# A change to a kernel

A Trainium2 kernel in Tile. Each change is traced through the code before it is run; then its result is given, and at the end why.

## The inputs

The reference program's inputs, by name, type and shape:

~~~text
L0_attn_x: float32 [16, 256, 128]
L0_attn_W_in: float32 [128, 256]
L0_attn_conv_x_w: float32 [4, 1, 128]
L0_attn_conv_x_b: float32 [128]
L0_attn_conv_z_w: float32 [4, 1, 128]
L0_attn_conv_z_b: float32 [128]
L0_attn_W_xdbl: float32 [128, 96]
L0_attn_W_dt: float32 [64, 128]
L0_attn_inv_dt: float32 [128]
L0_attn_D: float32 [128]
L0_attn_W_out: float32 [256, 128]
L0_attn_b_out: float32 [128]
L0_ffn_Wqkv: float32 [6, 128, 3072]
L0_ffn_q_scale: float32 [6, 64]
L0_ffn_k_scale: float32 [6, 64]
L0_ffn_Wo: float32 [6, 1024, 128]
L0_ffn_ln_g: float32 [6, 128]
L0_ffn_ln_b: float32 [6, 128]
L0_ffn_W1: float32 [6, 128, 682]
L0_ffn_b1: float32 [6, 682]
L0_ffn_W2: float32 [6, 341, 128]
L0_ffn_b2: float32 [6, 128]
~~~

## The kernel

This version passes the check below. Lines that stand in the diff are not repeated here, as marked.

~~~python
from contextlib import ExitStack
import concourse.bass as bass
import concourse.tile as tile
from concourse import mybir
from concourse._compat import with_exitstack
# ... lines 6 to 11 stand in the diff
B, L, DM = 16, 256, 128
NT = B * L
DEPTH = 6
H, DH, W = 16, 64, 32
NP = H // 2
DI = 341
CH = [(0, 128), (128, 128), (256, DI - 256)]
NS, DTR = 16, 64
# ... lines 20 to 25 stand in the diff
    PSUM = bass.MemoryType.PSUM
    const = ctx.enter_context(tc.tile_pool(name="const", bufs=1))
    wts = ctx.enter_context(tc.tile_pool(name="wts", bufs=1))
# ... lines 29 to 56 stand in the diff
    rot = const.tile([128, NB, 4, DH], FP, name="rot")
    nc.gpsimd.dma_start(out=rot, in_=a["rot"])
    lnp = const.tile([128, 2, DEPTH], FP, name="lnp")
    nc.gpsimd.dma_start(out=lnp, in_=a["ln"])
    b1 = const.tile([128, DEPTH, 6], FP, name="b1")
    nc.gpsimd.dma_start(out=b1, in_=a["b1"])
    b2 = const.tile([128, DEPTH], FP, name="b2")
    nc.gpsimd.dma_start(out=b2, in_=a["b2"])
    w_in = const.tile([128, 2 * DM], FP, name="w_in")
    nc.gpsimd.dma_start(out=w_in, in_=a["W_in"])
    w_xd = const.tile([128, DTR + 2 * NS], FP, name="w_xd")
    nc.gpsimd.dma_start(out=w_xd, in_=a["W_xdbl"])
    w_dt = const.tile([DTR, DM], FP, name="w_dt")
    nc.gpsimd.dma_start(out=w_dt, in_=a["W_dt"])
    w_out = const.tile([128, 2, DM], FP, name="w_out")
    nc.gpsimd.dma_start(out=w_out, in_=a["W_out"].rearrange("(c p) m -> p c m", p=128))
    mp = const.tile([128, 13], FP, name="mp")
    nc.gpsimd.dma_start(out=mp, in_=a["mp"])
    wqkv_of, wo_of, ffw_of, tab_of = {}, {}, {}, {}
    def load_wqkv(layer, i):
        w = wts.tile([128, H * DH], FP, name=f"wqkv{i}")
# ... lines 78 to 84 stand in the diff
        w1 = wts.tile([128, 2 * DI], FP, name="w1")
        nc.sync.dma_start(out=w1, in_=a["W1"][layer])
        w2 = wts.tile([128, 3, DM], FP, name="w2")
        for c, (c0, n) in enumerate(CH):
            nc.sync.dma_start(out=w2[0:n, c, :], in_=a["W2"][layer, c0 : c0 + n, :])
        ffw_of[layer] = w1, w2
    def load_tab(layer):
        qks = wts.tile([128, 4 * DH], FP, name="qks", bufs=2)
        nc.gpsimd.dma_start(out=qks, in_=a["qks"][layer].partition_broadcast(128))
        tab = wts.tile([128, NB, 4 * DH], FP, name="tab", bufs=2)
        nc.vector.tensor_tensor(
            tab,
            rot.rearrange("p n f d -> p n (f d)"),
            qks.unsqueeze(1).to_broadcast([128, NB, 4 * DH]),
# ... lines 99 to 253 stand in the diff
        nc.scalar.activation(
            xn, pt, AF.Identity,
            bias=lnp[:, 1, layer : layer + 1], scale=lnp[:, 0, layer : layer + 1],
# ... lines 257 to 265 stand in the diff
                    w1[:, i * DI + c0 : i * DI + c0 + n],
                    xn,
                    start=True,
                    stop=True,
                )
            gl = ff.tile([128, G], FP, name="gl", bufs=2)
            nc.scalar.activation(
                gl[0:n], ph[0:n, G : 2 * G], AF.Gelu, bias=b1[0:n, layer, 3 + c : 4 + c]
            )
            nc.vector.scalar_tensor_tensor(
                u[0:n, c, :],
                ph[0:n, 0:G],
                b1[0:n, layer, c : c + 1],
                gl[0:n],
                ALU.add,
                ALU.mult,
            )
        yield
        yield
        po = bank("po")
        for c, (c0, n) in enumerate(CH):
            nc.tensor.matmul(po, w2[0:n, c, :], u[0:n, c, :], start=(c == 0), stop=(c == 2))
        for hh, o in halves:
            res = xT[hh, 2 * g : 2 * g + 2, o : o + L]
            nc.vector.scalar_tensor_tensor(
                res,
                po[hh].rearrange("p (s t) -> p s t", s=2),
                b2[hh, layer : layer + 1],
                res,
                ALU.add,
                ALU.add,
            )
        if layer == DEPTH - 1:
            ending.append(g)
# ... lines 300 to 310 stand in the diff
            nc.tensor.transpose(pt[:, cc], sg[:, cc], ident)
        nc.vector.tensor_tensor(xr, pt.rearrange("p (n d) -> p n d", n=4), xr, ALU.add)
# ... lines 313 to 321 stand in the diff
        nc.gpsimd.memset(t[:, :, 0:W], 0.0)
    def product(n, i, pq):
        b = blocks[n]
# ... lines 325 to 332 stand in the diff
            cc = slice(c * 512, (c + 1) * 512)
# ... lines 334 to 343 stand in the diff
        tab = tab_of[b["layer"]]
        cos = tab[:, blk, 2 * i * DH : (2 * i + 1) * DH]
        sin = tab[:, blk, (2 * i + 1) * DH : (2 * i + 2) * DH]
        t1 = p.tile([128, 1024], FP, name="t1", bufs=4)
        nc.vector.tensor_tensor(
            t1.rearrange("p (h d) -> p h d", h=H),
            pq.rearrange("p (h d) -> p h d", h=H),
# ... lines 351 to 357 stand in the diff
            sin.rearrange("p (f d) -> p f d", f=2)
            .unsqueeze(1)
            .to_broadcast([128, H, 2, DH // 2]),
            ALU.mult,
        )
        nc.gpsimd.tensor_tensor(t1, t1, t2, ALU.add)
        b.setdefault("qk", []).append(t1)
# ... lines 365 to 374 stand in the diff
        v2 = v2s[blk]
        for r in range(2):
            o = r * 64
            if blk:
                before = vts[blk - 1].rearrange("p r c d -> p r (c d)")
                nc.sync.dma_start(out=v2[o : o + W, 0, :], in_=before[96:128, r, :])
            nc.sync.dma_start(out=v2[o + W : o + 64, 0, :], in_=vt[0:W, r, :])
            for j in range(1, 4):
# ... lines 383 to 405 stand in the diff
            nc.tensor.transpose(pt[:, cc], of[:, cc], ident)
        nc.scalar.copy(to, pt.rearrange("p (c t) -> p c t", c=NP))
    def turn(n):
        b = blocks[n]
# ... lines 410 to 432 stand in the diff
                k0 = blk * 128 + j * W
                for r in range(2):
                    rr = slice(r * 64, (r + 1) * 64)
                    nc.tensor.matmul(
                        sc4[jj, r, c, :],
                        qT[rr, c, jj],
                        kT[rr, c, k0 : k0 + 64],
                        start=False,
                        stop=True,
                        skip_group_check=True,
                    )
        top = p.tile([128, 2, NP], FP, name="top", bufs=2)
        nc.vector.tensor_reduce(
            top.rearrange("p r c -> p (r c)"),
            pscore.rearrange("p (h k) -> p h k", h=H),
# ... lines 448 to 506 stand in the diff
            nc.tensor.matmul(
                pw[:, 0:128],
                wo[:, c, :],
                b["oT"][:, c, :],
                start=(c == 0),
                stop=(c == NP - 1),
            )
        t0 = b["blk"] * 128
        for hh, o in halves:
# ... lines 516 to 522 stand in the diff
                next(feeds[0])
            except StopIteration:
# ... lines 525 to 530 stand in the diff
            if 0 <= n + 3 <= 5:
                first_norm(n + 5)
# ... lines 533 to 538 stand in the diff
            do(project, 3, 0)
# ... lines 540 to 555 stand in the diff
            if n >= 0 and n % 4 == 3:
                feeds.append(feed_forward(n // BL, n % BL // 4))
        for _ in scan:
            pass
        while feeds:
            feed()
        for g in ending:
            end(g)
def _constants():
    import numpy as np
    f = np.float32
# ... lines 567 to 573 stand in the diff
    freqs = t[:, None] * inv_freq[None, :]
    freqs = np.concatenate([freqs, freqs], -1)
    base = (half + f(0.4 * DH)) / f(1.4 * DH)
    power = (t - f(L // 2)) / f(W // 2)
    scale = base[None, :] ** power[:, None]
    scale = np.concatenate([scale, scale], -1)
    cos, sin = np.cos(freqs), np.sin(freqs)
    sin = np.concatenate([-sin[:, : DH // 2], sin[:, DH // 2 :]], -1)
    inv = f(1) / scale
    inv = f(8) * inv
    rot = np.stack([cos * scale, sin * scale, cos * inv, sin * inv], 1).astype(f)
    rot = rot.reshape(NB, 128, 4, DH).transpose(1, 0, 2, 3)
    return np.ascontiguousarray(mask), np.ascontiguousarray(rot)
def _laid_out(i):
    import numpy as np
    def n(name):
        return np.asarray(i[name])
    mask, rot = _constants()
    qs, ks = n("L0_ffn_q_scale"), n("L0_ffn_k_scale")
    def halves_swapped(s):
        return np.concatenate([s[:, DH // 2 :], s[:, : DH // 2]], -1)
    b1 = np.zeros((128, DEPTH, 6), np.float32)
    for part in range(2):
        for c, (c0, m) in enumerate(CH):
            at = part * DI + c0
            b1[:m, :, 3 * part + c] = n("L0_ffn_b1")[:, at : at + m].T
    mp = [n("L0_attn_conv_x_w")[:, 0, :].T, n("L0_attn_conv_x_b")[:, None]]
    mp += [n("L0_attn_conv_z_w")[:, 0, :].T, n("L0_attn_conv_z_b")[:, None]]
    mp += [n(f"L0_attn_{k}")[:, None] for k in ("inv_dt", "D", "b_out")]
    arrays = {
        "x": n("L0_attn_x").reshape(NT, DM),
        "W_in": n("L0_attn_W_in"),
        "W_xdbl": n("L0_attn_W_xdbl"),
        "W_dt": n("L0_attn_W_dt"),
        "W_out": n("L0_attn_W_out"),
        "mp": np.concatenate(mp, 1),
        "Wqkv": n("L0_ffn_Wqkv"),
        "Wo": n("L0_ffn_Wo"),
        "W1": n("L0_ffn_W1"),
        "W2": n("L0_ffn_W2"),
        "qks": np.concatenate([qs, halves_swapped(qs), ks, halves_swapped(ks)], 1),
        "ln": np.stack([n("L0_ffn_ln_g").T, n("L0_ffn_ln_b").T], 1),
        "b1": b1,
        "b2": n("L0_ffn_b2").T,
        "mask": mask,
        "rot": rot,
    }
    return {k: np.ascontiguousarray(v) for k, v in arrays.items()}
def kernel(**inputs):
    import concourse.bacc as bacc
    from concourse.bass_utils import run_bass_kernel_spmd as run
    nc = bacc.Bacc("TRN2", target_bir_lowering=False, num_devices=1)
    arrays = _laid_out(inputs)
    aps = {
        k: nc.dram_tensor(f"in_{k}", v.shape, mybir.dt.from_np(v.dtype), kind="ExternalInput").ap()
        for k, v in arrays.items()
    }
    out = nc.dram_tensor("out", (NT, DM), FP, kind="ExternalOutput").ap()
    with tile.TileContext(nc) as tc:
        tile_kernel(tc, aps, out)
    r = run(nc, [{f"in_{k}": v for k, v in arrays.items()}], core_ids=[0])
    return r.results[0]["out"].reshape(B, L, DM)
~~~

## The check

Each version is built for the chip and then run in the instruction-level simulator with its race detector on. The run must end, and the outputs must be finite and agree with the reference within bounds. A version can fail by a data race, a semaphore race, a deadlock, NaN or inf, wrong values, a read of memory that it has not written, or a refusal by the build. The simulator fills memory that was never written with NaN and refuses most reads of bytes that still belong to an earlier tile. Tile gives a tile its slot at its first write; tiles of one tag take their slots in the order in which the code first writes them, while other ready work may be reordered; a deadlock over slots is found when the kernel is built.

## Change 1, to the kernel above

~~~diff
--- before.py
+++ after.py
@@ -6,6 +6,7 @@
 from concourse.masks import make_identity
 FP = mybir.dt.float32
 BF = mybir.dt.bfloat16
+I32 = mybir.dt.int32
 AF = mybir.ActivationFunctionType
 ALU = mybir.AluOpType
 AX = mybir.AxisListType
@@ -20,6 +21,7 @@
 G = 512
 NG = NT // G
 NB = L // 128
+VW = DH + 1
 @with_exitstack
 def tile_kernel(ctx: ExitStack, tc: tile.TileContext, a, out):
     nc = tc.nc
@@ -29,28 +31,25 @@
     p = ctx.enter_context(tc.tile_pool(name="at", bufs=1))
     ff = ctx.enter_context(tc.tile_pool(name="ff", bufs=1))
     mb = ctx.enter_context(tc.tile_pool(name="mb", bufs=1))
-    psx = ctx.enter_context(tc.tile_pool(name="psx", bufs=2, space=PSUM))
-    psy = ctx.enter_context(tc.tile_pool(name="psy", bufs=1, space=PSUM))
+    far = ctx.enter_context(tc.tile_pool(name="far", bufs=2, space=bass.MemoryType.DRAM))
+    pst = ctx.enter_context(tc.tile_pool(name="pst", bufs=1, space=PSUM))
     psz = ctx.enter_context(tc.tile_pool(name="psz", bufs=2, space=PSUM))
-    def two_x(name):
-        return psx.tile([128, 1024], FP, name=name, tag="x")
-    def two_y(name):
-        return psy.tile([128, 1024], FP, name=name, tag="y")
+    def pair(name, which):
+        return pst.tile([128, 1024], FP, name=name, tag=which)
     def bank(name):
         return psz.tile([128, G], FP, name=name, tag="z")
     xT = const.tile([128, B, L + 1], FP, name="xT")
     nc.gpsimd.memset(xT[64:128, :, 0:1], 0.0)
     halves = ((slice(0, 64), 0), (slice(64, 128), 1))
-    sT = const.tile([128, NT], FP, name="sT")
     x_rows = a["x"].rearrange("(n p) d -> p n d", p=128)
     out_rows = out.rearrange("(n p) d -> p n d", p=128)
     ident = const.tile([128, 128], FP, name="ident")
     make_identity(nc, ident)
-    mhalf = const.tile([128, 2 * H], FP, name="mhalf")
+    mhalf = const.tile([128, 4], FP, name="mhalf")
     nc.gpsimd.memset(mhalf, -0.5)
-    mask_f = p.tile([128, 2, 64], FP, name="mask_f")
+    mask_f = p.tile([128, 3, 64], FP, name="mask_f")
     nc.gpsimd.dma_start(out=mask_f, in_=a["mask"])
-    mask = const.tile([128, 2, 64], BF, name="mask")
+    mask = const.tile([128, 3, 64], BF, name="mask")
     nc.vector.tensor_copy(mask, mask_f)
     ident_h = const.tile([128, 128], BF, name="ident_h")
     nc.vector.tensor_copy(ident_h, ident)
@@ -78,7 +77,7 @@
         nc.sync.dma_start(out=w, in_=a["Wqkv"][layer, :, i * 1024 : (i + 1) * 1024])
         wqkv_of[layer, i] = w
     def load_wo(layer):
-        wo = wts.tile([128, NP, DM], FP, name="wo")
+        wo = wts.tile([128, NP, DM], FP, name="wo", bufs=2)
         nc.sync.dma_start(out=wo, in_=a["Wo"][layer].rearrange("(c p) m -> p c m", p=128))
         wo_of[layer] = wo
     def load_ffn_weights(layer):
@@ -99,155 +98,187 @@
             ALU.mult,
         )
         tab_of[layer] = tab
-    def row_stats(pool, xt):
-        mv = pool.tile([128, 4, 2], FP, name="mv", bufs=2)
-        for i in range(4):
+    def bn_rows(pool, mv, xt, which):
+        for i in which:
             st = pool.tile([128, 6], FP, name="st", bufs=2)
             nc.vector.bn_stats(st, xt[:, i, :])
             nc.vector.bn_aggr(mv[:, i, :], st)
+    def row_rstd(pool, mv):
         rstd = pool.tile([128, 4], FP, name="rstd", bufs=2)
         nc.vector.tensor_scalar_add(rstd, mv[:, :, 1], 1e-5)
-        nc.gpsimd.tensor_tensor(rstd, rstd, mhalf[:, 0:4], ALU.pow)
-        return mv, rstd
-    def row_norm(xt, mv, rstd, name):
-        normed(xt, mv, rstd)
-        return turned(xt, name)
-    def normed(xt, mv, rstd):
+        nc.gpsimd.tensor_tensor(rstd, rstd, mhalf, ALU.pow)
+        return rstd
+    def row_stats(pool, xt):
+        mv = pool.tile([128, 4, 2], FP, name="mv", bufs=2)
+        bn_rows(pool, mv, xt, range(4))
+        return mv, row_rstd(pool, mv)
+    def normed(pool, to, xt, mv, rstd):
+        shift = pool.tile([128, 4], FP, name="shift", bufs=2)
+        nc.vector.scalar_tensor_tensor(shift, mv[:, :, 0], -1.0, rstd, ALU.mult, ALU.mult)
         for i in range(4):
-            nc.vector.tensor_scalar(
-                xt[:, i, :], xt[:, i, :], mv[:, i, 0:1], rstd[:, i : i + 1],
-                ALU.subtract, ALU.mult,
+            nc.scalar.activation(
+                to[:, i, :], xt[:, i, :], AF.Identity,
+                bias=shift[:, i : i + 1], scale=rstd[:, i : i + 1],
             )
     def turned(xt, name):
         pt = bank(name)
         for i in range(4):
             nc.tensor.transpose(pt[:, i * 128 : (i + 1) * 128], xt[:, i, :], ident)
         return pt
-    def load_rows(pool, g, name):
-        xt = pool.tile([128, 4, DM], FP, name=name)
+    def load_rows(pool, g, name, tag=None):
+        xt = pool.tile([128, 4, DM], FP, name=name, tag=tag or name)
         nc.sync.dma_start(out=xt, in_=x_rows[:, 4 * g : 4 * g + 4, :])
         return xt
     def first_norm(g):
         xt = load_rows(ff, g, "xt")
-        pt = row_norm(xt, *row_stats(ff, xt), "pt1")
+        normed(ff, xt, xt, *row_stats(ff, xt))
+        pt = turned(xt, "pt1")
         for hh, o in halves:
             nc.scalar.copy(
                 xT[hh, 2 * g : 2 * g + 2, o : o + L], pt[hh].rearrange("p (s t) -> p s t", s=2)
             )
-    def scan_branch():
-        for g in range(NG):
-            xt = load_rows(mb, g, "xt_")
+    s_of = {}
+    def before_scan(g, to):
+        xt = load_rows(mb, g, "xt_", "pad")
+        yield
+        mv = mb.tile([128, 4, 2], FP, name="mv", bufs=2)
+        bn_rows(mb, mv, xt, range(2))
+        yield
+        bn_rows(mb, mv, xt, range(2, 4))
+        stats = mv, row_rstd(mb, mv)
+        yield
+        normed(mb, xt, xt, *stats)
+        yield
+        pt = turned(xt, "pt1")
+        xg = mb.tile([128, G], FP, name="xg", tag="q")
+        nc.scalar.copy(xg, pt)
+        yield
+        cvs = []
+        for half in range(2):
+            pz = bank("pz")
+            nc.tensor.matmul(
+                pz, w_in[:, half * 128 : (half + 1) * 128], xg, start=True, stop=True
+            )
+            pad = mb.tile([128, 2, L + 3], FP, name="pad", tag="pad")
+            nc.gpsimd.memset(pad[:, :, 0:1], 0.0)
+            nc.gpsimd.memset(pad[:, :, L + 1 : L + 3], 0.0)
+            nc.scalar.copy(pad[:, :, 1 : L + 1], pz.rearrange("p (s t) -> p s t", s=2))
             yield
-            stats = row_stats(mb, xt)
-            yield
-            pt = row_norm(xt, *stats, "pt1")
-            xg = mb.tile([128, G], FP, name="xg")
-            nc.scalar.copy(xg, pt)
-            yield
-            cvs = []
-            for half in range(2):
-                pz = bank("pz")
-                nc.tensor.matmul(
-                    pz, w_in[:, half * 128 : (half + 1) * 128], xg, start=True, stop=True
-                )
-                pad = mb.tile([128, 2, L + 3], FP, name="pad")
-                nc.gpsimd.memset(pad[:, :, 0:1], 0.0)
-                nc.gpsimd.memset(pad[:, :, L + 1 : L + 3], 0.0)
-                nc.scalar.copy(pad[:, :, 1 : L + 1], pz.rearrange("p (s t) -> p s t", s=2))
-                cv = mb.tile([128, 2, L], FP, name=f"cv{half}")
-                k0 = 5 * half
-                nc.vector.tensor_scalar(
-                    cv, pad[:, :, 0:L], mp[:, k0 : k0 + 1], mp[:, k0 + 4 : k0 + 5],
+            cv = mb.tile([128, 2, L], FP, name=f"cv{half}")
+            k0 = 5 * half
+            nc.vector.tensor_scalar(
+                cv, pad[:, :, 0:L], mp[:, k0 : k0 + 1], mp[:, k0 + 4 : k0 + 5],
+                ALU.mult, ALU.add,
+            )
+            for k in range(1, 4):
+                nc.vector.scalar_tensor_tensor(
+                    cv, pad[:, :, k : k + L], mp[:, k0 + k : k0 + k + 1], cv,
                     ALU.mult, ALU.add,
                 )
-                for k in range(1, 4):
-                    nc.vector.scalar_tensor_tensor(
-                        cv, pad[:, :, k : k + L], mp[:, k0 + k : k0 + k + 1], cv,
-                        ALU.mult, ALU.add,
-                    )
-                cvs.append(cv.rearrange("p s t -> p (s t)"))
+                if k == 1:
+                    yield
+            cvs.append(cv.rearrange("p s t -> p (s t)"))
+            yield
+        for cv in cvs:
+            nc.scalar.activation(cv, cv, AF.Silu)
+        u, z = cvs
+        to["z"] = far.tile([128, G], FP, name="z")
+        nc.sync.dma_start(out=to["z"], in_=z)
+        yield
+        pl = bank("pl")
+        nc.tensor.matmul(pl[0 : DTR + 2 * NS], w_xd, u, start=True, stop=True)
+        low = mb.tile([DTR + 2 * NS, G], FP, name="low", tag="w")
+        nc.scalar.copy(low, pl[0 : DTR + 2 * NS])
+        rows = to["rows"] = far.tile([2, NS, G], FP, name="rows")
+        nc.sync.dma_start(
+            out=rows.rearrange("r n t -> (r n) t"), in_=low[DTR : DTR + 2 * NS]
+        )
+        yield
+        pd = bank("pd")
+        nc.tensor.matmul(pd, w_dt, low[0:DTR], start=True, stop=True)
+        delta = v = mb.tile([128, G], FP, name="v", bufs=2)
+        nc.vector.tensor_scalar(v, pd, mp[:, 10:11], mp[:, 10:11], ALU.add, ALU.add)
+        e = mb.tile([128, G], FP, name="e")
+        nc.scalar.activation(e, v, AF.Abs)
+        nc.scalar.activation(e, e, AF.Exp, scale=-1.0)
+        yield
+        w = mb.tile([128, G], FP, name="w", tag="w")
+        nc.vector.tensor_scalar_add(w, e, 2.0)
+        nc.vector.reciprocal(w[:, 0:L], w[:, 0:L])
+        yield
+        nc.vector.reciprocal(w[:, L:G], w[:, L:G])
+        nc.gpsimd.tensor_tensor(w, w, e, ALU.mult)
+        w2_ = e
+        nc.gpsimd.tensor_tensor(w2_, w, w, ALU.mult)
+        yield
+        q = mb.tile([128, G], FP, name="q", tag="q")
+        nc.vector.tensor_scalar_mul(q, w2_, 1.0 / 17.0)
+        for k in range(7, 0, -1):
+            nc.vector.scalar_tensor_tensor(q, q, 1.0 / (2 * k + 1), w2_, ALU.add, ALU.mult)
+            if k in (5, 3):
                 yield
-            for cv in cvs:
-                nc.scalar.activation(cv, cv, AF.Silu)
-            u, z = cvs
+        yield
+        nc.vector.scalar_tensor_tensor(q, q, 1.0, w, ALU.add, ALU.mult)
+        nc.vector.tensor_scalar_max(v, v, 0.0)
+        nc.vector.scalar_tensor_tensor(delta, q, 2.0, v, ALU.mult, ALU.add)
+        yield
+        du = mb.tile([128, G], FP, name="du", bufs=2)
+        nc.vector.tensor_tensor(du, delta, u, ALU.mult)
+        nc.gpsimd.memset(delta[:, L : L + 1], 1e30)
+        y = mb.tile([128, G], FP, name="y", bufs=2)
+        nc.vector.tensor_scalar_mul(y, u, mp[:, 11:12])
+        to.update(delta=delta, du=du, y=y)
+        yield
+    def states(g, of):
+        rows, delta, du, y = of["rows"], of["delta"], of["du"], of["y"]
+        bc, dA, hs = {}, {}, {}
+        for n in range(-2, NS + 1):
+            if n + 2 < NS:
+                bc[n + 2] = mb.tile([128, 2, G], FP, name="bc", bufs=3)
+                nc.sync.dma_start(out=bc[n + 2], in_=rows[:, n + 2, :].partition_broadcast(128))
+            if 0 <= n - 1:
+                nc.gpsimd.tensor_tensor(hs[n - 1], bc[n - 1][:, 1, :], hs[n - 1], ALU.mult)
+                nc.gpsimd.tensor_tensor(y, y, hs[n - 1], ALU.add)
+            if 0 <= n < NS:
+                hs[n] = mb.tile([128, G], FP, name="hs", bufs=2)
+                nc.vector.tensor_tensor_scan(
+                    hs[n], dA[n], bc[n][:, 0, :], 0.0, ALU.mult, ALU.add
+                )
+            if 0 <= n + 1 < NS:
+                dA[n + 1] = mb.tile([128, G], FP, name="dA", bufs=2)
+                nc.scalar.activation(dA[n + 1], delta, AF.Exp, scale=-float(n + 2))
+                nc.gpsimd.tensor_tensor(
+                    bc[n + 1][:, 0, :], bc[n + 1][:, 0, :], du, ALU.mult
+                )
+            if n == NS - 1:
+                z = of["zt"] = mb.tile([128, G], FP, name="z", tag="pad")
+                nc.sync.dma_start(out=z, in_=of["z"])
             yield
-            pl = bank("pl")
-            nc.tensor.matmul(pl[0:DTR], w_xd[:, 0:DTR], u, start=True, stop=True)
-            low = mb.tile([DTR, G], FP, name="w")
-            nc.scalar.copy(low, pl[0:DTR])
-            yield
-            pd = bank("pd")
-            nc.tensor.matmul(pd, w_dt, low, start=True, stop=True)
-            delta = v = mb.tile([128, G], FP, name="v")
-            nc.vector.tensor_scalar(v, pd, mp[:, 10:11], mp[:, 10:11], ALU.add, ALU.add)
-            e = mb.tile([128, G], FP, name="e")
-            nc.scalar.activation(e, v, AF.Abs)
-            nc.scalar.activation(e, e, AF.Exp, scale=-1.0)
-            yield
-            w = mb.tile([128, G], FP, name="w")
-            nc.vector.tensor_scalar_add(w, e, 2.0)
-            nc.vector.reciprocal(w, w)
-            yield
-            nc.gpsimd.tensor_tensor(w, w, e, ALU.mult)
-            w2_ = e
-            nc.gpsimd.tensor_tensor(w2_, w, w, ALU.mult)
-            yield
-            q = mb.tile([128, G], FP, name="q")
-            nc.vector.tensor_scalar_mul(q, w2_, 1.0 / 17.0)
-            for k in range(7, 0, -1):
-                nc.vector.scalar_tensor_tensor(
-                    q, q, 1.0 / (2 * k + 1), w2_, ALU.add, ALU.mult
-                )
-                if k == 4:
-                    yield
-            yield
-            nc.vector.scalar_tensor_tensor(q, q, 1.0, w, ALU.add, ALU.mult)
-            nc.vector.tensor_scalar_max(v, v, 0.0)
-            nc.vector.scalar_tensor_tensor(delta, q, 2.0, v, ALU.mult, ALU.add)
-            du = mb.tile([128, G], FP, name="du")
-            nc.vector.tensor_tensor(du, delta, u, ALU.mult)
-            nc.gpsimd.memset(delta[:, L : L + 1], 1e30)
-            y = mb.tile([128, G], FP, name="xg")
-            nc.vector.tensor_scalar_mul(y, u, mp[:, 11:12])
-            yield
-            for n in range(NS):
-                pb, pc = bank("pb"), bank("pc")
-                for to, col in ((pb, DTR + n), (pc, DTR + NS + n)):
-                    nc.tensor.matmul(
-                        to, w_xd[:, col : col + 1].to_broadcast([128, 128]), u,
-                        start=True, stop=True,
-                    )
-                dA = mb.tile([128, G], FP, name="dA", bufs=2)
-                nc.scalar.activation(dA, delta, AF.Exp, scale=-float(n + 1))
-                dBu = mb.tile([128, G], FP, name="dBu")
-                nc.vector.tensor_tensor(dBu, pb, du, ALU.mult)
-                hs = mb.tile([128, G], FP, name="hs", bufs=2)
-                nc.vector.tensor_tensor_scan(hs, dA, dBu, 0.0, ALU.mult, ALU.add)
-                nc.vector.tensor_tensor(hs, pc, hs, ALU.mult)
-                nc.gpsimd.tensor_tensor(y, y, hs, ALU.add)
-                yield
-            po = bank("po")
-            nc.tensor.matmul(po, w_out[:, 0, :], y, start=True, stop=False)
-            nc.tensor.matmul(po, w_out[:, 1, :], z, start=False, stop=True)
-            nc.scalar.activation(
-                sT[:, g * G : (g + 1) * G], po, AF.Identity, bias=mp[:, 12:13]
-            )
-            yield
+        po = bank("po")
+        nc.tensor.matmul(po, w_out[:, 0, :], y, start=True, stop=False)
+        nc.tensor.matmul(po, w_out[:, 1, :], of["zt"], start=False, stop=True)
+        nc.scalar.activation(y, po, AF.Identity, bias=mp[:, 12:13])
+        s_of[g] = far.tile([128, G], FP, name="s", bufs=NG)
+        nc.sync.dma_start(out=s_of[g], in_=y)
+        yield
     def feed_forward(layer, g):
         if g == 0:
             load_ffn_weights(layer)
         w1, w2 = ffw_of[layer]
+        yield
+        yield
         pt = bank("pt1")
         for i in range(4):
             c0 = (i % NB) * 128
             nc.tensor.transpose(
                 pt[:, i * 128 : (i + 1) * 128], xT[:, 2 * g + i // NB, c0 : c0 + 128], ident
             )
+        pt = pt.rearrange("p (n d) -> p n d", n=4)
+        stats = row_stats(ff, pt)
+        yield
         xt = ff.tile([128, 4, DM], FP, name="xt")
-        nc.scalar.copy(xt, pt.rearrange("p (n d) -> p n d", n=4))
-        stats = row_stats(ff, xt)
-        yield
-        normed(xt, *stats)
+        normed(ff, xt, pt, *stats)
+        yield
         yield
         pt = turned(xt, "pt1")
         xn = ff.tile([128, G], FP, name="xn")
@@ -257,9 +288,10 @@
         )
         yield
         yield
+        yield
         u = ff.tile([128, 3, G], FP, name="u")
         for c, (c0, n) in enumerate(CH):
-            ph = two_y("ph") if c == 1 else two_x("ph")
+            ph = pair("ph", "cab"[c])
             for i in range(2):
                 nc.tensor.matmul(
                     ph[0:n, i * G : (i + 1) * G],
@@ -300,11 +332,13 @@
         yield
     def end(g):
         xr = load_rows(ff, g, "xr")
+        sT = ff.tile([128, G], FP, name="sT")
+        nc.sync.dma_start(out=sT, in_=s_of[g])
         sg = ff.tile([128, 2, L], FP, name="xn")
         for hh, o in halves:
             nc.scalar.activation(sg[hh], xT[hh, 2 * g : 2 * g + 2, o : o + L], AF.Silu)
         sg = sg.rearrange("p s t -> p (s t)")
-        nc.vector.tensor_tensor(sg, sg, sT[:, g * G : (g + 1) * G], ALU.mult)
+        nc.vector.tensor_tensor(sg, sg, sT, ALU.mult)
         pt = bank("pt1")
         for i in range(4):
             cc = slice(i * 128, (i + 1) * 128)
@@ -313,9 +347,11 @@
         nc.sync.dma_start(out=out_rows[:, 4 * g : 4 * g + 4, :], in_=xr)
     BL = B * NB
     blocks = [dict(layer=n // BL, s=n % BL // NB, blk=n % NB) for n in range(DEPTH * BL)]
-    vts = [const.tile([128, 2, NP, DH], FP, name=f"vt{i}") for i in range(NB)]
-    v2s = [const.tile([128, 4, NP * DH], FP, name=f"v2{i}") for i in range(NB)]
+    vts = [const.tile([128, 2, NP, VW], FP, name=f"vt{i}") for i in range(NB)]
+    v2s = [const.tile([128, 4, NP * VW], FP, name=f"v2{i}") for i in range(NB)]
     kTs = [const.tile([128, NP, W + L], FP, name=f"kT{i}") for i in range(2)]
+    for t in vts:
+        nc.gpsimd.memset(t[:, :, :, DH : DH + 1], 1.0)
     for o in (0, 64):
         nc.gpsimd.memset(v2s[0][o : o + W, 0, :], 0.0)
     for t in kTs:
@@ -325,8 +361,6 @@
         layer, s, blk = b["layer"], b["s"], b["blk"]
         if n % BL == 0:
             load_wqkv(layer, i)
-            if i == 0:
-                load_tab(layer)
         wq = wqkv_of[layer, i]
         xb = xT[:, s, blk * 128 : (blk + 1) * 128]
         for c in range(2):
@@ -334,10 +368,10 @@
             nc.tensor.matmul(pq[:, cc], xb, wq[:, cc], start=True, stop=True)
         return pq
     def project(n, i):
-        pq = blocks[n]["pq"] = product(n, i, two_x("pq"))
+        pq = blocks[n]["pq"] = product(n, i, pair("pq", "b"))
         sq = p.tile([128, 1024], FP, name="sq", bufs=2)
         nc.scalar.activation(sq, pq, AF.Square)
-        blocks[n].setdefault("sq", []).append(sq)
+        blocks[n]["sq"] = sq
     def rotate(n, i):
         b = blocks[n]
         blk, pq = b["blk"], b["pq"]
@@ -351,7 +385,7 @@
             cos.unsqueeze(1).to_broadcast([128, H, DH]),
             ALU.mult,
         )
-        t2 = p.tile([128, 1024], FP, name="t2", bufs=2)
+        t2 = p.tile([128, 1024], FP, name="t2")
         nc.vector.tensor_tensor(
             t2.rearrange("p (h f d) -> p h f d", h=H, f=2),
             pq.rearrange("p (h f d) -> p h f d", h=H, f=2)[:, :, ::-1, :],
@@ -365,10 +399,10 @@
     def values(n):
         b = blocks[n]
         blk = b["blk"]
-        pq = product(n, 2, two_x("pq"))
+        pq = product(n, 2, pair("pq", "c"))
         vt = vts[blk]
         nc.scalar.copy(
-            vt.rearrange("p r c d -> p c r d"),
+            vt[:, :, :, 0:DH].rearrange("p r c d -> p c r d"),
             pq.rearrange("p (c r d) -> p c r d", c=NP, r=2),
         )
         vt = vt.rearrange("p r c d -> p r (c d)")
@@ -383,23 +417,39 @@
                 nc.sync.dma_start(
                     out=v2[o : o + 64, j, :], in_=vt[W * (j - 1) : W * (j + 1), r, :]
                 )
+    def lengths(n, i):
+        b = blocks[n]
+        if i == 0:
+            b["ss"] = p.tile([128, 2 * H], FP, name="ss", bufs=2)
+        nc.vector.tensor_reduce(
+            b["ss"][:, i * H : (i + 1) * H],
+            b["sq"].rearrange("p (h d) -> p h d", h=H),
+            AX.X,
+            ALU.add,
+        )
     def scale(n):
         b = blocks[n]
-        ss = p.tile([128, 2 * H], FP, name="ss", bufs=2)
+        ss = b["ss"]
+        nc.vector.tensor_scalar_max(ss, ss, 1e-24)
+        y = p.tile([128, 2 * H], FP, name="y", bufs=2)
+        yi = y.bitcast(I32)
+        nc.vector.tensor_scalar(yi, ss.bitcast(I32), 1, None, ALU.logical_shift_right)
+        nc.vector.tensor_scalar(yi, yi, -1.0, float(0x5F3759DF), ALU.mult, ALU.add)
+        nc.gpsimd.tensor_scalar(ss, ss, -0.5, None, ALU.mult)
+        t = p.tile([128, 2 * H], FP, name="t", bufs=2)
+        for _ in range(3):
+            nc.gpsimd.tensor_tensor(t, y, y, ALU.mult)
+            nc.gpsimd.tensor_tensor(t, t, ss, ALU.mult)
+            nc.gpsimd.tensor_scalar(t, t, 1.5, None, ALU.add)
+            nc.gpsimd.tensor_tensor(y, y, t, ALU.mult)
         for i in range(2):
-            nc.vector.tensor_reduce(
-                ss[:, i * H : (i + 1) * H],
-                b["sq"][i].rearrange("p (h d) -> p h d", h=H),
-                AX.X,
-                ALU.add,
-            )
-        rn = b["rn"] = p.tile([128, 2 * H], FP, name="rn", bufs=3)
-        nc.vector.tensor_scalar_max(ss, ss, 1e-24)
-        nc.gpsimd.tensor_tensor(rn, ss, mhalf, ALU.pow)
-        t3 = b["qk"][1].rearrange("p (h d) -> p h d", h=H)
-        nc.gpsimd.tensor_tensor(
-            t3, t3, rn[:, H : 2 * H].unsqueeze(2).to_broadcast([128, H, DH]), ALU.mult
-        )
+            t3 = b["qk"][i].rearrange("p (h d) -> p h d", h=H)
+            nc.gpsimd.tensor_tensor(
+                t3,
+                t3,
+                y[:, i * H : (i + 1) * H].unsqueeze(2).to_broadcast([128, H, DH]),
+                ALU.mult,
+            )
     def transposed(to, of, pt):
         for c in range(NP):
             cc = slice(c * 128, (c + 1) * 128)
@@ -410,23 +460,24 @@
         blk = b["blk"]
         kT = b["kT"] = kTs[b["s"] % 2]
         qT = b["qT"] = p.tile([128, NP, 128], FP, name="qT")
-        transposed(qT, b["qk"][0], two_y("pt"))
-        transposed(kT[:, :, W + blk * 128 : W + (blk + 1) * 128], b["qk"][1], two_x("pt"))
+        transposed(qT, b["qk"][0], pair("pt", "c"))
+        transposed(kT[:, :, W + blk * 128 : W + (blk + 1) * 128], b["qk"][1], pair("pt", "a"))
     def score(n):
         b = blocks[n]
         blk, qT, kT = b["blk"], b["qT"], b["kT"]
-        pscore = two_y("pscore")
-        sc4 = b["sc4"] = pscore.rearrange("p (r c k) -> p r c k", r=2, c=NP)
-        m = mask[:, 0 if blk == 0 else 1, :]
-        for r in range(2):
-            nc.tensor.matmul(
-                sc4[:, r],
-                ident_h,
-                m.unsqueeze(1).to_broadcast([128, NP, 64]),
-                start=True,
-                stop=False,
-                skip_group_check=True,
-            )
+        pscore = pair("pscore", "c")
+        sc4 = pscore.rearrange("p (r c k) -> p r c k", r=2, c=NP)
+        for j in range(4):
+            for r in range(2):
+                jj, ii = slice(j * W, (j + 1) * W), slice((j + r) % 4 * W, ((j + r) % 4 + 1) * W)
+                nc.tensor.matmul(
+                    sc4[jj, r],
+                    ident_h[ii, ii],
+                    mask[ii, r if blk == 0 else 2, :].unsqueeze(1).to_broadcast([W, NP, 64]),
+                    start=True,
+                    stop=False,
+                    skip_group_check=True,
+                )
         for c in range(NP):
             for j in range(4):
                 jj = slice(j * W, (j + 1) * W)
@@ -448,59 +499,60 @@
             AX.X,
             ALU.max,
         )
-        nb = b["nb"] = p.tile([128, 2, NP], FP, name="nb", bufs=2)
-        nc.vector.scalar_tensor_tensor(
-            nb, top, -1.0, b["rn"][:, 0:H].rearrange("p (c r) -> p r c", r=2),
-            ALU.mult, ALU.mult,
+        at = b["at"] = p.tile([128, 1024], FP, name="at")
+        nc.vector.tensor_tensor(
+            at.rearrange("p (c r k) -> p r c k", c=NP, r=2),
+            sc4,
+            top.unsqueeze(3).to_broadcast([128, 2, NP, 64]),
+            ALU.subtract,
         )
     def soften(n):
-        b = blocks[n]
-        at = b["at"] = p.tile([128, 1024], FP, name="at")
-        den = p.tile([128, 2, NP], FP, name="den", bufs=2)
-        for h in range(H):
-            c, r = h // 2, h % 2
-            nc.scalar.activation(
-                at[:, h * 64 : (h + 1) * 64], b["sc4"][:, r, c, :], AF.Exp,
-                bias=b["nb"][:, r, c : c + 1], scale=b["rn"][:, h : h + 1],
-                accum_out=den[:, r, c : c + 1],
-            )
-        b["den"] = p.tile([128, 2, NP], FP, name="rden", bufs=2)
-        nc.vector.reciprocal(b["den"], den)
+        at = blocks[n]["at"]
+        nc.scalar.activation(at, at, AF.Exp)
     def turn_weights(n):
         b = blocks[n]
         b["aT"] = p.tile([128, NP, 128], FP, name="aT")
-        transposed(b["aT"], b["at"], two_x("pt"))
+        transposed(b["aT"], b["at"], pair("pt", "a"))
     def attend(n):
         b = blocks[n]
         aT, v2 = b["aT"], v2s[b["blk"]]
-        o = b["o"] = p.tile([128, 1024], FP, name="o")
-        pav = two_x("pav").rearrange("p (r c d) -> p r c d", r=2, c=NP)
-        for c in range(NP):
+        b["pav"] = pair("pav", "a").rearrange("p (r x) -> p r x", r=2)[:, :, 0 : 7 * VW]
+        b["pav"] = b["pav"].rearrange("p r (c d) -> p r c d", c=7)
+        b["pav7"] = [bank("pav7") for r in range(2)]
+        for c in (7, 0, 1, 2, 3, 4, 5, 6):
             for j in range(4):
                 jj = slice(j * W, (j + 1) * W)
                 for r in range(2):
                     rr = slice(r * 64, (r + 1) * 64)
                     nc.tensor.matmul(
-                        pav[jj, r, c, :],
+                        b["pav7"][r][jj, 0:VW] if c == 7 else b["pav"][jj, r, c, :],
                         aT[rr, c, jj],
-                        v2[rr, j, c * DH : (c + 1) * DH],
+                        v2[rr, j, c * VW : (c + 1) * VW],
                         start=True,
                         stop=True,
                     )
+    def divide(n):
+        b = blocks[n]
+        o = b["o"] = p.tile([128, 1024], FP, name="o")
+        o4 = o.rearrange("p (c r d) -> p r c d", c=NP, r=2)
+        den = p.tile([128, 2, NP], FP, name="den", bufs=2)
+        for r in range(2):
+            last = b["pav7"][r]
+            nc.vector.reciprocal(den[:, r, 7:8], last[:, DH : DH + 1])
+            nc.scalar.activation(o4[:, r, 7, :], last[:, 0:DH], AF.Copy, scale=den[:, r, 7:8])
+        nc.vector.reciprocal(den[:, :, 0:7].unsqueeze(3), b["pav"][:, :, :, DH : DH + 1])
         nc.vector.tensor_tensor(
-            o.rearrange("p (c r d) -> p r c d", c=NP, r=2),
-            pav,
-            b["den"].unsqueeze(3).to_broadcast([128, 2, NP, DH]),
+            o4[:, :, 0:7, :],
+            b["pav"][:, :, :, 0:DH],
+            den[:, :, 0:7].unsqueeze(3).to_broadcast([128, 2, 7, DH]),
             ALU.mult,
         )
     def turn_out(n):
         b = blocks[n]
         b["oT"] = p.tile([128, NP, 128], FP, name="oT")
-        transposed(b["oT"], b["o"], two_y("pt"))
+        transposed(b["oT"], b["o"], pair("pt", "a"))
     def close(n):
         b = blocks[n]
-        if n % BL == 0:
-            load_wo(b["layer"])
         wo = wo_of[b["layer"]]
         pw = bank("pw")
         for c in range(NP):
@@ -516,7 +568,19 @@
             res = xT[hh, b["s"], t0 + o : t0 + o + 128]
             nc.vector.tensor_tensor(res, pw[hh, 0:128], res, ALU.add)
         blocks[n] = None
-    scan, feeds, ending = scan_branch(), [], []
+    feeds, ending = [], []
+    def branch():
+        to = {}
+        for _ in before_scan(0, to):
+            yield
+        for g in range(NG):
+            of, to = to, {}
+            two = [states(g, of), before_scan(g + 1, to) if g + 1 < NG else iter(())]
+            for _ in range(21):
+                for one in two:
+                    next(one, None)
+                    yield
+    scan = branch()
     def feed():
         if feeds:
             try:
@@ -525,6 +589,8 @@
                 feeds.pop(0)
     last = DEPTH * BL - 1
     with tc.manual_schedule():
+        load_tab(0)
+        load_wo(0)
         for g in range(2):
             first_norm(g)
         for n in range(-3, last + 1):
@@ -533,6 +599,11 @@
             def do(step, ahead, *args):
                 if 0 <= n + ahead <= last:
                     step(n + ahead, *args)
+            if n % BL == BL // 2 and n // BL + 1 < DEPTH:
+                load_tab(n // BL + 1)
+                load_wo(n // BL + 1)
+            feed()
+            do(lengths, 2, 1)
             do(scale, 2)
             do(turn_weights, 0)
             do(score, 1)
@@ -540,16 +611,17 @@
             do(soften, 1)
             do(rotate, 3, 0)
             do(attend, 0)
+            do(divide, 0)
+            do(lengths, 3, 0)
+            do(values, 1)
             next(scan, None)
             feed()
             do(project, 3, 1)
             do(rotate, 3, 1)
             do(turn_out, 0)
-            do(values, 1)
             do(turn, 2)
             feed()
-            if n % 4 == 0:
-                next(scan, None)
+            next(scan, None)
             do(close, 0)
             if ending:
                 end(ending.pop(0))
@@ -567,7 +639,8 @@
     row, key = np.arange(128)[:, None] % W, np.arange(64)[None, :]
     seen = (key >= row) & (key <= row + W)
     first = seen & ((np.arange(128)[:, None] >= W) | (key >= W))
-    mask = np.where(np.stack([first, seen], 1), f(0), f(-1e30)).astype(f)
+    mask = np.stack([first, np.roll(first, W, 0), seen], 1)
+    mask = np.where(mask, f(0), f(-1e30)).astype(f)
     half = np.arange(0, DH, 2, dtype=f)
     inv_freq = f(1) / f(10000) ** (half / f(DH))
     t = np.arange(L, dtype=f)
~~~

### Trace

1. Hunks in order.
 - Adds `I32` and `VW = 65`.
 - Pools: DRAM pool `far`; PSUM tags a, b, c (one buffer of two banks each); tag z keeps two banks. `sT` leaves `const`; `mhalf` becomes 4 wide; `mask` gains a third plane.
 - `wo` gets 2 buffers.
 - Row norm: statistics split up, `normed` moves to ScalarE, `before_scan`/`states` replace `scan_branch`; `bc`, `rows`, `z`, `s` are new.
 - `feed_forward`: statistics read PSUM, more yields, `ph` tags "cab".
 - `end` loads `sT` back from DRAM.
 - `vts`/`v2s` rows become 65 wide with a ones column.
 - `lengths`, `scale` (bit-trick rsqrt), `score` (32-row mask matmuls), `soften`, `attend`, `divide` are rewritten.
 - The loop gets new steps and early `load_tab`/`load_wo`; the host mask has three planes.

2. PSUM space. Tags a, b, c take 3 × 2 = 6 banks and z takes 2, so 8 of 8. It fits exactly.

3. SBUF bytes per partition, each tile rounded to 32.
 - const: xT 16448, vts 8320, v2s 16640, kTs 18432, the rest 6496, giving 66336.
 - wts: wqkv 12288, wo 8192, w1 2752, w2 1536, qks 2048, tab 4096, giving 30912.
 - at: sq 8192, t1 16384, t2 4096, five 4096 tiles (qT, at, aT, o, oT), mask_f 768, small ones 1024, giving 50944.
 - ff: 18688.
 - mb: pad 2080, q 2048, cv 4096, w 2048, v 4096, e 2048, du 4096, y 4096, bc 12288, dA 4096, hs 4096, small 256, giving 45344.
 - The total is 212224. The Trainium skill's SBUF page leaves about 208 KiB, 212992 bytes. It fits with a few hundred bytes to spare, as far as the printed tiles go.

4. Mask values. `sc4[jj, r]` takes `mask[ii, ...]` with `ii` at row tile (j+r)%4. For r=1 and block 0, plane 1 is `np.roll(first, W, 0)`, so row tile j+1 holds the rows of tile j. j=3 wraps to tile 0, which the roll fills with tile 3. `seen` repeats every 32 rows, so plane 2 suits every tile. `ident_h[ii, ii]` is a 32×32 identity, and 8×64 = 512 columns fill one bank.

5. Do those starts lose a sum? Each mask matmul starts bank r, quadrant j, with all 512 columns, once. Later q·k matmuls use `start=False` and add. No second start hits that bank and quadrant, so every mask value survives.

6. Do row tiles collide? The Trainium skill's PSUM page names two row tiles of one tiling mode writing one bank × quadrant at once as an error. The eight mask writes are on distinct bank × quadrant pairs. The q·k write to quadrant 3 of bank 0 comes from rows 0:64, while its mask write came from row tile 3. Between them in program order lie `mask(3,1)` and six q·k matmuls. TensorE's page states starts and ends in program order but also concurrency of tiles, and no printed wait separates the pair. It is a conflict only if the two writes are of one tiling mode.

7. Ones column. `vts` gets 1.0 at column 64 once; `values` writes only `0:DH`. The `v2` DMAs move whole 65-wide rows, and the zero head of `v2s[0]` is 65 wide as well, with masked weights of zero. The sum of weights lands in column 64. In `attend`, 7×65 = 455 columns stay inside bank r, and head pair 7 has one z bank per r, so the row halves never share a bank. All matmuls there are single groups.

8. z slots. `attend` takes both. Could `pt` of `feed_forward`, now held over a yield, block it? Calls per iteration: A at the top, B after scan, C after `turn`. A feed has 11 yields, hence 12 calls, over 4 iterations. It starts at A: call 3 (`pt`, stats) is a C and call 4 (`normed`) the next A. `attend` falls between A and B, so it never meets the held bank. `close` and scan in between each need one bank and free it in the same step.

9. Pairs. `pq` on b is read by `rotate` before its next use; `pscore` on c is fully read in `score`; `pav` on a is read in `divide`, directly after `attend`; `ph` runs in call 9, also a C, after `turn`. No pair is held across another user.

10. Counts of the scan. `before_scan` yields 21 times; call 21 does `to.update`, and `range(21)` gives exactly 21. `states` has 19 + 1 yields. Tag pad: xt_, pad, pad finish by call 11, and `z` comes at trip 18. `v`, `du` and `y` have two buffers for the overlap. The whole is 21 + 8×42 = 357 calls; at two per iteration that ends near n = 176, and `s_of[g]` exists before each `end(g)`.

11. `bc` with 3 buffers. At n=1, `bc[3]` is written before the code reads `bc[0]`. Is that a cycle? The DMA waits for the release of `bc[0]`, whose last reader is the GpSimd product with `hs[0]`. That reader needs only the scan of trip 0 and the old DMA, nothing from `bc[3]`. So there is no cycle. At n=13, `bc[15]` behaves alike; later trips load no `bc`.

12. `scale`. The shift works on raw bits; `yi*-1 + 0x5F3759DF` runs in fp32, where rounding near 2^30 costs some tens of units, harmless for a guess. Three Newton steps take 3% to about 1e-7. The floor 1e-24 gives y near 1e12, with finite squares. Query and key are both scaled, so the later softmax needs no `rn`. `lengths(3,0)` reads `sq` before `project(3,1)` replaces the name, and `lengths(2,1)` reads it one trip later, with two buffers.

13. Engines. The new GpSimd operands are all SBUF tiles; PSUM reads are by VectorE and ScalarE, one PSUM tensor per VectorE op. `low` holds 96 partitions, `w_dt` uses 0:64, and the DMA takes 64:96, which is 32 rows for `rows`. `delta[:, L]` is set after `du`, so the reset factor becomes exp(-huge) = 0.

14. Tables. `load_tab(1)` and `load_wo(1)` at n=16 precede `rotate` at n=29 and `close` at n=32; layer 2's at n=48 come after layer 0's last use at n=31.

15. Weighing. Nothing found fails on every schedule. The riskiest new access is the mask write of step 6, with `bc` second; the reader in step 11, `bc[n - 1][:, 1, :]`, has no path back to the waiting DMA, and the mask planes carry the right rows. The forecast is a pass, with a possible row-tile conflict as the main remaining risk.

Verdict before the run: it passes the check (chance of passing: 74 in 100).

### Result

The version passed the check. It also gave the right result on a Trainium2 chip.

## Why change 1 passed

A near version deadlocked:

~~~text
DeadlockException: Deadlock detected!
Tile pav7_1896 (needed by I-1898, InstMatmult from kernel.py::525) is waiting for a slot of tag 'z' of pool 'psz' (bufs=2); all of that tag's slots are held by pav7_1895, pt1_1753.
If the tiles on a line above must be live at the same time, raise bufs= for their tag or give some of them another tag.
  line 703, in kernel: with tile.TileContext(nc) as tc:
~~~

From that version to this one:

~~~diff
--- before.py
+++ after.py
@@ -266,4 +266,6 @@
             load_ffn_weights(layer)
         w1, w2 = ffw_of[layer]
+        yield
+        yield
         pt = bank("pt1")
         for i in range(4):
~~~

The tightest place is tag `z`: two banks, and `attend` takes both with `b["pav7"] = [bank("pav7") for r in range(2)]`. `feed_forward` now holds a third candidate, `pt = bank("pt1")`, across a `yield` until `normed(ff, xt, pt, *stats)`.

The line that keeps it right is the pair of `yield`s before `pt = bank("pt1")`. There are three `feed()` calls per iteration: before `attend`, after `divide`, and after `turn`. With the pair, call 3 writes `pt` and takes its statistics at the last of these, and call 4 reads it for the last time at the next iteration's first, before `attend`. The 12 calls fill exactly four iterations, so each feed keeps this phase.

The near version lacks the pair. Call 1 then writes `pt` before `attend`, and its last reader, the `normed` of call 2, comes only after `divide`. The message shows that state: `pav7_1896` waits while `pav7_1895` and `pt1_1753` hold both slots. The latter is likely `feed_forward`'s first `pt`, since several calls share the name. Its `normed` then follows `divide`'s two ScalarE `AF.Copy` activations, which between them need both `pav7` banks; that this queue order closes the cycle is likely, as the message does not name it.

The deciding rule is that Tile releases a slot only when all accesses to its tile are done; the code's `bufs=2` gives the two slots, and the message names their holders.

The trace in hindsight. The forecast was right. Step 8 decided it: it placed call 3 after `turn`, call 4 at the next iteration's start, and `attend` between the first two feeds of an iteration, which is exactly what the near version gets wrong.



Recounted: 212224 bytes of SBUF, 11 yields in `feed_forward`, 21 in `before_scan`, 357 scan calls. Step 3 covers only printed tiles, as it says.

The pass settles step 11's doubt about `bc` as to deadlock. For step 6, the simulator raised no conflict and the chip run gave the right result. The 32-row mask matmuls are new, so the earlier kernel did not have that doubt.

To carry over. When a change keeps a PSUM tile live across a `yield`, number the generator's calls against the loop's call sites. Then check that no step between the write and the last read takes every slot of that tag.
